# A change to a kernel

A Trainium2 kernel in Tile for eight cores. Each change is traced through the code before it is run; then its result is given, and at the end why.

## The inputs

From the reference program:

~~~python
kernel_name = 'mk_seq_postln_d1_jaxref_r4_19c1e3'
~~~

The reference program's inputs, by name, type and shape, before any split over the cores:

~~~text
L0_attn_x: bfloat16 [4, 1024, 512]
L0_attn_w_qkv: bfloat16 [512, 6144]
L0_attn_w_o: bfloat16 [2048, 512]
L0_ffn_router_w: bfloat16 [32, 512]
L0_ffn_e_bias: bfloat16 [32]
L0_ffn_W_gate: bfloat16 [32, 512, 256]
L0_ffn_W_up: bfloat16 [32, 512, 256]
L0_ffn_W_down: bfloat16 [32, 256, 512]
L0_ffn_shared_gate: bfloat16 [512, 512]
L0_ffn_shared_up: bfloat16 [512, 512]
L0_ffn_shared_down: bfloat16 [512, 512]
~~~

## The kernel

This version passes the check below. Parts that the changes do not touch are left out, as marked.

~~~python
import numpy as np
import ml_dtypes
import concourse.bass as bass
import concourse.tile as tile
from concourse import mybir
_N_CORES = 8
F32 = mybir.dt.float32
BF = mybir.dt.bfloat16
I32 = mybir.dt.int32
U32 = mybir.dt.uint32
ALU = mybir.AluOpType
ACT = mybir.ActivationFunctionType
AX = mybir.AxisListType
GROUPS = [list(range(8))]
ALL8 = ("core_a", "core_b", "hbm")
B, S, D = 4, 1024, 512
NH, DH = 16, 128
E, K, I = 32, 4, 256
CAP = 160
SCALE_QK = 1.0 / float(np.sqrt(np.float32(DH)))
def input_shard_spec():
    return {
        "L0_ffn_W_gate": (ALL8, None, None),
        "L0_ffn_W_up": (ALL8, None, None),
        "L0_ffn_W_down": (ALL8, None, None),
    }
def _consts():
# ... lines 28 to 31 left out
    c["upper"] = (t[:, None] <= t[None, :]).astype(np.float32).astype(bf)
    pb, pj, pr = t // 32, (t % 32) // 8, t % 8
    blk = pb * 8 + pr
    c["tri"] = ((pj[:, None] == pj[None, :]) & (blk[:, None] < blk[None, :])).astype(np.float32).astype(bf)
    sl = np.arange(640)
# ... lines 37 to 40 left out
    c["iota32"] = np.tile(np.arange(32, dtype=np.float32), (128, 1))
# ... lines 42 to 45 left out
    c["iota128"] = np.tile(np.arange(128, dtype=np.float32), (128, 1)).astype(bf)
    c["jrow"] = np.repeat((pj[:, None] == np.arange(4)[None, :]).astype(np.float32), 128, 1).astype(bf)
    c["pidx"] = np.arange(128, dtype=np.float32)[:, None]
    c["cbase"] = np.tile((e // 4 * 128).astype(np.float32), (128, 1))
# ... lines 50 to 66 left out
def _weave(main, *fills):
    for step, _ in enumerate(main):
        for start, per, g in fills:
            if step >= start:
                for _ in range(per):
                    next(g, None)
def _drain(*gens):
    live = list(gens)
    while live:
        for g in list(live):
            try:
                next(g)
            except StopIteration:
                live.remove(g)
def _seq(*parts):
    for p in parts:
        if callable(p):
            p = p()
        if p is not None and hasattr(p, "__next__"):
            yield from p
        else:
            yield
def _wait(n):
    for _ in range(n):
        yield
def kernel(tc: tile.TileContext, ins: dict, outs: list) -> None:
# ... lines 93 to 102 left out
    x1_dram = nc.dram_tensor("x1_all", [B * S, D], BF)
    y_dram = [nc.dram_tensor(f"y_all{i}", [E * CAP, D], BF) for i in range(3)]
    from contextlib import ExitStack
    with ExitStack() as st:
        cp = st.enter_context(tc.tile_pool(name="const", bufs=1))
        wp = st.enter_context(tc.tile_pool(name="wts", bufs=1))
        big = st.enter_context(tc.tile_pool(name="big", bufs=1))
        sm = st.enter_context(tc.tile_pool(name="small", bufs=2))
        keep = st.enter_context(tc.tile_pool(name="keep", bufs=1))
        psS = st.enter_context(tc.tile_pool(name="psS", bufs=2, space=bass.MemoryType.PSUM))
        psO = st.enter_context(tc.tile_pool(name="psO", bufs=1, space=bass.MemoryType.PSUM))
        psM = st.enter_context(tc.tile_pool(name="psM", bufs=2, space=bass.MemoryType.PSUM))
        def pipeline(slow):
            def cload(name, shape, dt, src=None):
                t = cp.tile(shape, dt, name="c_" + name)
                nc.sync.dma_start(out=t[:], in_=cd[name][:, :] if src is None else src)
                return t
            ident = cload("ident", [128, 128], BF)
            xn0 = big.tile([128, 8, D], BF, name="xn", tag="xn", bufs=2)
# ... lines 122 to 124 left out
            wq_sb = wp.tile([128, 4, 2, 256], BF, name="wq_sb")
# ... lines 126 to 128 left out
            xown = keep.tile([128, B, D], BF, name="xown")
            nc.scalar.dma_start(out=xown[:], in_=x[:, bass.ds(pid_act * 128, 128), :].rearrange("b p d -> p b d"))
            ones1 = cload("ones1", [128, 1], F32)
            wv_sb = big.tile([128, 4, 2048], BF, name="wv_sb", tag="wvx", bufs=1)
# ... lines 133 to 135 left out
            wo_sb = wp.tile([128, 16, D], BF, name="wo_sb")
# ... lines 137 to 139 left out
            rwn = big.tile([32, D], BF, name="rwn", tag="pr", bufs=8)
# ... lines 141 to 143 left out
            ebb = cp.tile([128, 32], BF, name="ebb")
            nc.sync.dma_start(out=ebb[:], in_=eb.rearrange("(o e) -> o e", o=1).broadcast_to([128, 32]))
            mhalf = cp.tile([128, 1], F32, name="mhalf")
# ... lines 147 to 160 left out
            rwT = wp.tile([128, 4, 32], BF, name="rwT")
            def load_router():
                ps = psM.tile([128, 4, 32], BF, name="pm")
                for c in range(4):
                    nc.tensor.transpose(ps[:, c, :], rwn[:, c * 128:(c + 1) * 128], ident[:32, :32])
                nc.vector.tensor_copy(rwT[:], ps[:])
            def load_T(w, name, dst):
                n = big.tile([128, 4, 512], BF, name="wnat", tag="xn", bufs=2)
                nc.sync.dma_start(out=n[:], in_=w.rearrange("(c p) d -> p c d", p=128))
                t = wp.tile([128, 4, 512], BF, name=name)
                dst.append(t)
                yield from _wait(6)
                for dk in range(4):
                    p = psM.tile([128, 512], BF, name="pm")
                    for ik in range(4):
                        nc.tensor.transpose(p[:, ik * 128:(ik + 1) * 128], n[:, ik, dk * 128:(dk + 1) * 128], ident[:])
                    nc.vector.tensor_copy(t[:, dk, :], p[:])
                    yield
            wd_sb = wp.tile([128, 4, 2, 512], BF, name="wd_sb")
            def load_experts():
                wgu = big.tile([128, 2, 4, 4, 256], BF, name="wgu", tag="wvx", bufs=1)
                wg_sb, wu_sb = wgu[:, 0], wgu[:, 1]
                for j in range(4):
                    nc.sync.dma_start(out=wg_sb[:, j], in_=wg[j].rearrange("(c p) i -> p c i", p=128))
                    nc.sync.dma_start(out=wu_sb[:, j], in_=wu[j].rearrange("(c p) i -> p c i", p=128))
                    nc.sync.dma_start(out=wd_sb[:, j], in_=wd[j].rearrange("(c p) d -> p c d", p=128))
                return wg_sb, wu_sb
            carry = [keep.tile([32, 1], F32, name=f"carry{b}") for b in range(B + 1)]
            nc.vector.memset(carry[0][:], 0.0)
            dtab = keep.tile([128, 128], BF, name="dtab")
            nc.vector.memset(dtab[:], 0.0)
            wts_k, row_k, x1s_k = [], [], []
            xTs = [big.tile([128, 8, 4, 128], BF, name="xT", bufs=2) for b in range(1)]
            def ev(i):
                return nc.vector.tensor_copy if i % 2 else nc.scalar.copy
            def transpose_x0():
                xT = xTs[0]
                for n in range(8):
                    p = psM.tile([128, 512], BF, name="pm")
                    for c in range(4):
                        nc.tensor.transpose(p[:, c * 128:(c + 1) * 128], xn0[:, n, c * 128:(c + 1) * 128], ident[:])
                    ev(n)(xT[:, n, :, :], p[:].rearrange("p (c t) -> p c t", c=4))
            xoT = keep.tile([128, B, 4, 128], BF, name="xoT")
            def transpose_own():
                for b in range(B):
                    p = psM.tile([128, 512], BF, name="pm")
                    for c in range(4):
                        nc.tensor.transpose(p[:, c * 128:(c + 1) * 128], xown[:, b, c * 128:(c + 1) * 128], ident[:])
                    nc.vector.tensor_copy(xoT[:, b, :, :], p[:].rearrange("p (c t) -> p c t", c=4))
            def gather_xT(b):
                xT = big.tile([128, 8, 4, 128], BF, name="xT", bufs=2)
                xTs.append(xT)
                with tc.collective(replica_groups=GROUPS, stream="x", shared_outs=[xT[:]], sems=1) as cc:
                    (s,) = cc.sems
                    inc = cc.remote_dma_broadcast_einops(xT[:], xoT[:, b], remote_sem=s, repeat="R p c f -> S p R c f")
                    cc.wait_inc(s, inc, acquire=[xT[:]])
            vT = big.tile([128, B, 2, 8, 128], F32, name="vT", bufs=1)
            def project_v():
                for c16 in range(16):
                    r, h = c16 // 2, c16 % 2
                    p = psM.tile([128, 512], F32, name="pm")
                    for c in range(4):
                        nc.tensor.matmul(p[:].rearrange("p (b t) -> p b t", b=B), wv_sb[:, c, c16 * 128:(c16 + 1) * 128],
                                         xoT[:, :, c, :], start=(c == 0), stop=(c == 3))
                    ev(c16)(vT[:, :, h, r, :], p[:].rearrange("p (b t) -> p b t", b=B))
                    yield
            qks = {}
            def project(b):
                xT = xTs[b]
                qks[b] = {}
                for h in range(2):
                    for s2 in (1, 0):
                        t = qks[b][h, s2] = big.tile([128, S], BF, name="qk", bufs=8)
                        for half in range(2):
                            p = psM.tile([128, 512], F32, name="pm")
# ... lines 236 to 243 left out
            def scores(b, h, qt):
                p = psS.tile([128, S], F32, name="S")
                for half in range(2):
                    nc.tensor.matmul(p[:, half * 512:(half + 1) * 512], qks[b][h, 0][:, qt * 128:(qt + 1) * 128],
                                     qks[b][h, 1][:, half * 512:(half + 1) * 512], start=True, stop=True)
                return p
            accs = []
            c4s, rsums = {}, {}
            def attend(b):
                c4 = c4s[b] = big.tile([128, 8, 4], BF, name="c4", bufs=2)
                rs = sm.tile([128, 2, 8], F32, name="rsum")
                rb = sm.tile([128, 2, 8], BF, name="rb")
                prs, cps = {}, {}
                def colsum(h, qt):
                    if qt == 0:
                        cps[h] = psO.tile([128, 8, 8], F32, name="cps")
                    for kt in range(8):
                        nc.tensor.matmul(cps[h][:, qt, kt:kt + 1], prs[h, qt][:, kt * 128:(kt + 1) * 128],
                                         rb[:, h, qt:qt + 1], start=True, stop=True)
                    if qt == 7:
                        cs = sm.tile([128, 8], F32, name="cs")
                        nc.vector.reduce_sum(cs[:], cps[h][:].rearrange("p q k -> p k q"), axis=AX.X)
                        nc.vector.tensor_copy(c4[:, :, h], cs[:])
                        nc.vector.tensor_tensor(c4[:, :, 2 + h], cs[:], c4[:, :, h], op=ALU.subtract)
                def recip(h, qt):
                    with nc.allow_low_precision(reason="the reciprocal row sums are matmul operands"):
                        nc.vector.reciprocal(rb[:, h, qt:qt + 1], rs[:, h, qt:qt + 1])
                steps = [(h, qt) for h in range(2) for qt in range(8)]
                LAG = 4
                for i, (h, qt) in enumerate(steps):
                    p = scores(b, h, qt)
                    pr = prs[h, qt] = big.tile([128, S], BF, name="pr", tag="pr", bufs=8)
                    if slow:
                        m = sm.tile([128, 1], F32, name="slow_m")
                        nc.vector.reduce_max(m[:], p[:], axis=AX.X)
                        nm = sm.tile([128, 1], F32, name="slow_nm")
                        nc.vector.tensor_scalar(nm[:], m[:], -SCALE_QK, None, op0=ALU.mult)
                        nc.scalar.activation(pr[:], p[:], ACT.Exp, bias=nm[:], scale=SCALE_QK, accum_out=rs[:, h, qt:qt + 1])
                    else:
                        nc.scalar.activation(pr[:], p[:], ACT.Exp, scale=SCALE_QK, accum_out=rs[:, h, qt:qt + 1])
                    if i >= LAG:
                        colsum(*steps[i - LAG])
                    if i >= 2:
                        recip(*steps[i - 2])
                    yield
                for i in range(LAG):
                    if i < 2:
                        recip(*steps[14 + i])
                    colsum(*steps[16 - LAG + i])
                rsums[b] = rs
            def count_safe(b):
                rs = rsums[b]
                ok = sm.tile([128, 16], F32, name="ok")
                ok2 = sm.tile([128, 16], F32, name="ok2")
                cnt = sm.tile([128, 1], F32, name="okc")
                rf = rs[:].rearrange("p h q -> p (h q)")
                nc.vector.tensor_scalar(ok[:], rf, float(2.0 ** -60), None, op0=ALU.is_ge)
                nc.vector.scalar_tensor_tensor(ok2[:], rf, float(2.0 ** 60), ok[:], op0=ALU.is_le, op1=ALU.mult,
                                               accum_out=cnt[:])
                acc = keep.tile([128, 4], F32, name=f"okacc{b}")
                if b == 0:
                    nc.vector.tensor_copy(acc[:], cnt[:].broadcast_to([128, 4]))
                else:
                    nc.vector.tensor_tensor(acc[:], accs[b - 1][:], cnt[:].broadcast_to([128, 4]), op=ALU.add)
                accs.append(acc)
            def exchange_c(b):
                c4 = c4s[b]
                p = psM.tile([4, 8, 128], BF, name="pm")
                for kt in range(8):
                    nc.tensor.transpose(p[:, kt, :], c4[:, kt, :], ident[:])
                cs = sm.tile([4, 8, 128], BF, name="csend", bufs=1)
                nc.vector.tensor_copy(cs[:, 0:4], p[:, 0:4])
                nc.scalar.copy(cs[:, 4:8], p[:, 4:8])
                crecv = sm.tile([4, 8, 128], BF, name="crecv")
                with tc.collective(replica_groups=GROUPS, stream="c", shared_outs=[crecv[:]], sems=1) as cc:
                    (s,) = cc.sems
                    inc = cc.remote_dma_broadcast_einops(crecv[:], cs[:], remote_sem=s, rearrange="R p S f -> S p R f")
                    cc.wait_inc(s, inc, acquire=[crecv[:]])
                crs[b] = crecv
            def exchange_flags():
                pf = psM.tile([4, 1], F32, name="pm")
                nc.tensor.matmul(pf[:], accs[3][:], ones1[:], start=True, stop=True)
                fs = sm.tile([4, 8, 8], BF, name="fsend", bufs=1)
                nc.vector.tensor_scalar(fs[:], pf[:].unsqueeze(2).broadcast_to([4, 8, 8]), 2048.0 * B - 0.5, None, op0=ALU.is_lt)
                frecv = sm.tile([4, 8, 8], BF, name="frecv", bufs=1)
                with tc.collective(replica_groups=GROUPS, stream="c", shared_outs=[frecv[:]], sems=1) as cc:
                    (s,) = cc.sems
                    inc = cc.remote_dma_broadcast_einops(frecv[:], fs[:], remote_sem=s, rearrange="R p S f -> S p R f")
                    cc.wait_inc(s, inc, acquire=[frecv[:]])
                return frecv
            def layernorm_stats(t):
                stt = sm.tile([128, 6], F32, name="bnst")
                nc.vector.bn_stats(stt[:], t)
                mv = sm.tile([128, 2], F32, name="bnmv")
                nc.vector.bn_aggr(mv[:], stt[:])
                ve = sm.tile([128, 1], F32, name="bnve")
                nc.vector.tensor_scalar(ve[:], mv[:, 1:2], 1e-5, None, op0=ALU.add)
                y = sm.tile([128, 1], F32, name="bny")
                sh = sm.tile([128, 1], I32, name="bnsh")
                nc.vector.tensor_scalar(sh[:], ve[:].bitcast(I32), 1, None, op0=ALU.logical_shift_right)
                nc.vector.tensor_scalar(y[:].bitcast(I32), sh[:], -1.0, float(0x5F3759DF), op0=ALU.mult, op1=ALU.add)
                for c in (3.0, 12.0, 768.0):
                    z = sm.tile([128, 1], F32, name="bnz")
                    nc.vector.scalar_tensor_tensor(z[:], y[:], ve[:], y[:], op0=ALU.mult, op1=ALU.mult)
                    y2 = sm.tile([128, 1], F32, name="bny")
                    nc.vector.scalar_tensor_tensor(y2[:], z[:], c, y[:], op0=ALU.subtract, op1=ALU.mult)
                    y = y2
                rs = sm.tile([128, 1], F32, name="bnrs")
                nc.vector.tensor_scalar(rs[:], y[:], -1.0 / 8192.0, None, op0=ALU.mult)
                return mv, rs
            def tokens(b):
                while b not in crs:
                    yield
                crecv = crs[b]
                vc = [big.tile([128, 8, 128], BF, name="vc", tag="pr", bufs=8) for _ in range(2)]
                pa = psO.tile([128, 512], F32, name="pa")
                for i in range(5):
                    if i < 4:
                        h, half = i // 2, i % 2
                        p = psM.tile([128, 4, 128], F32, name="pm")
                        nc.tensor.matmul(p[:], hsel[:, h, :], crecv[:, half * 4:(half + 1) * 4, :], start=True, stop=True)
                        nc.vector.tensor_tensor(vc[h][:, half * 4:(half + 1) * 4, :], p[:], vT[:, b, h, half * 4:(half + 1) * 4, :], op=ALU.mult)
                    if i >= 1:
                        h, half = (i - 1) // 2, (i - 1) % 2
                        for r in range(half * 4, half * 4 + 4):
                            nc.tensor.matmul(pa[:], vc[h][:, r, :], wo_sb[:, 2 * r + h, :],
                                             start=(i == 1 and r == 0), stop=(i == 4 and r == 7))
                    yield
                t = sm.tile([128, D], F32, name="tsum", bufs=1)
                nc.vector.tensor_tensor(t[:], pa[:], xown[:, b, :], op=ALU.add)
                mv, rs = layernorm_stats(t[:])
                nmr = sm.tile([128, 1], F32, name="x1nmr", bufs=1)
                nc.vector.scalar_tensor_tensor(nmr[:], mv[:, 0:1], -1.0, rs[:], op0=ALU.mult, op1=ALU.mult)
                x1h = sm.tile([128, D], BF, name="x1h")
                nc.scalar.activation(x1h[:], t[:], ACT.Identity, bias=nmr[:], scale=rs[:])
                x1 = keep.tile([128, D], F32, name=f"x1s{b}")
                nc.vector.tensor_scalar(x1[:], t[:], mv[:, 0:1], rs[:], op0=ALU.subtract, op1=ALU.mult)
                x1l = sm.tile([128, D], BF, name="x1l", bufs=1)
                nc.vector.tensor_tensor(x1l[:], x1[:], x1h[:], op=ALU.subtract)
                yield from _wait(lat["ln"])
                p = psM.tile([128, 8, 128], BF, name="pm")
                for c in range(4):
                    nc.tensor.transpose(p[:, c, :], x1h[:, c * 128:(c + 1) * 128], ident[:])
                for c in range(4):
                    nc.tensor.transpose(p[:, 4 + c, :], x1l[:, c * 128:(c + 1) * 128], ident[:])
                exchange_x1(b, dict(x1h=x1h))
                x1T = keep.tile([128, 4, 128], BF, name=f"x1T{b}")
                nc.vector.tensor_copy(x1T[:], p[:, 0:4, :])
                x1lT = sm.tile([128, 4, 128], BF, name="x1lT", bufs=1)
                nc.scalar.copy(x1lT[:], p[:, 4:8, :])
                yield from _wait(1)
                pl = psM.tile([128, 32], F32, name="pm")
                for c in range(8):
                    nc.tensor.matmul(pl[:], (x1T if c < 4 else x1lT)[:, c % 4, :], rwT[:, c % 4, :], start=(c == 0), stop=(c == 7))
                yield
                ex = sm.tile([128, 32], F32, name="r_ex")
                nc.scalar.activation(ex[:], pl[:], ACT.Exp, scale=-1.0)
                nc.vector.tensor_scalar(ex[:], ex[:], 1.0, None, op0=ALU.add)
                sc0 = sm.tile([128, 32], F32, name="r_sc0")
                nc.vector.reciprocal(sc0[:], ex[:])
                sc = sm.tile([128, 32], F32, name="r_sc")
                nc.vector.tensor_tensor(sc[:], sc0[:], ebb[:], op=ALU.add)
                v4 = sc[:].rearrange("p (g c) -> p g c", c=4)
                pr6 = sm.tile([128, 8, 6], F32, name="r_p6", bufs=1)
                nc.vector.tensor_tensor(pr6[:, :, 0:3], v4[:, :, 0:3], v4[:, :, 1:4], op=ALU.add)
                nc.vector.tensor_tensor(pr6[:, :, 3:5], v4[:, :, 0:2], v4[:, :, 2:4], op=ALU.add)
                nc.vector.tensor_tensor(pr6[:, :, 5], v4[:, :, 0], v4[:, :, 3], op=ALU.add)
                gs = sm.tile([128, 8], F32, name="r_gs")
                nc.vector.reduce_max(gs[:], pr6[:], axis=AX.X)
                yield
                g8 = sm.tile([128, 8], F32, name="r_g8")
                gi = sm.tile([128, 8], U32, name="r_gi")
                nc.vector.max(g8[:], gs[:])
                nc.vector.max_index(gi[:], g8[:], gs[:])
                g3 = sm.tile([128, 8, 3], F32, name="r_g3", bufs=1)
                nc.vector.tensor_tensor(g3[:], iota32[:, 0:8].unsqueeze(2).broadcast_to([128, 8, 3]),
                                        gi[:, 0:3].unsqueeze(1).broadcast_to([128, 8, 3]), op=ALU.is_equal)
                gm = sm.tile([128, 8], F32, name="r_gm")
                nc.vector.reduce_sum(gm[:], g3[:], axis=AX.X)
                mk = sm.tile([128, 32], F32, name="r_mk")
                nc.vector.tensor_tensor(mk[:].rearrange("p (g c) -> p g c", c=4), sc[:].rearrange("p (g c) -> p g c", c=4),
                                        gm[:].unsqueeze(2).broadcast_to([128, 8, 4]), op=ALU.mult)
                yield
                m8 = sm.tile([128, 8], F32, name="r_m8")
                mi = sm.tile([128, 8], U32, name="r_mi")
                nc.vector.max(m8[:], mk[:])
                nc.vector.max_index(mi[:], m8[:], mk[:])
                oh = keep.tile([128, 4, 32], BF, name=f"oh{b}")
                nc.vector.tensor_tensor(oh[:], iota32[:].unsqueeze(1).broadcast_to([128, 4, 32]),
                                        mi[:, 0:4].unsqueeze(2).broadcast_to([128, 4, 32]), op=ALU.is_equal)
                yield from _wait(lat["r"])
                pc = psM.tile([32, 128], F32, name="pm")
                for k in range(4):
                    nc.tensor.matmul(pc[:], oh[:, k, :], upper[:], start=(k == 0), stop=(k == 3))
                cT = sm.tile([32, 128], BF, name="cT")
                nc.vector.tensor_copy(cT[:], pc[:])
                tk = tks[b] = dict(x1h=x1h, cT=cT, oh=oh, x1s=x1, x1T=x1T)
                calls[b] = exchange_tok(b, tk)
                yield
                ei = keep.tile([128, 4], F32, name=f"ei{b}")
                nc.vector.tensor_copy(ei[:], mi[:, 0:4])
                tk["ei"] = ei
                ow = sm.tile([128, 4, 32], F32, name="r_ow", bufs=1)
                nc.vector.tensor_tensor(ow[:], oh[:], sc0[:].unsqueeze(1).broadcast_to([128, 4, 32]), op=ALU.mult)
                w4 = sm.tile([128, 4], F32, name="r_w4")
                nc.vector.reduce_sum(w4[:], ow[:], axis=AX.X)
                wsum = sm.tile([128, 1], F32, name="r_ws")
                nc.vector.reduce_sum(wsum[:], w4[:], axis=AX.X)
                nc.vector.tensor_scalar(wsum[:], wsum[:], 1e-20, None, op0=ALU.add)
                wr = sm.tile([128, 1], F32, name="r_wr")
                nc.vector.reciprocal(wr[:], wsum[:])
                wk = keep.tile([128, 4], F32, name=f"wk{b}")
                nc.vector.tensor_scalar(wk[:], w4[:], wr[:], 2.5, op0=ALU.mult, op1=ALU.mult)
                tk["wk"] = wk
                yield
            def shared(b):
                tk = tks[b]
                sgT, suT, sdT = shT
                x1T = tk["x1T"]
                h = big.tile([128, 4, 128], BF, name="sh_h", tag="pr", bufs=8)
                for ik in range(4):
                    pg = psM.tile([128, 2, 128], F32, name="pm")
                    for c in range(4):
                        nc.tensor.matmul(pg[:, 0, :], sgT[:, c, ik * 128:(ik + 1) * 128], x1T[:, c, :], start=(c == 0), stop=(c == 3))
                    for c in range(4):
                        nc.tensor.matmul(pg[:, 1, :], suT[:, c, ik * 128:(ik + 1) * 128], x1T[:, c, :], start=(c == 0), stop=(c == 3))
                    th = sm.tile([128, 128], F32, name="sh_th", bufs=1)
                    nc.scalar.activation(th[:], pg[:, 0, :], ACT.Tanh, scale=0.5)
                    tg = sm.tile([128, 128], F32, name="sh_tg", bufs=1)
                    nc.vector.scalar_tensor_tensor(tg[:], th[:], 1.0, pg[:, 0, :], op0=ALU.add, op1=ALU.mult)
                    nc.vector.scalar_tensor_tensor(h[:, ik, :], tg[:], 0.5, pg[:, 1, :], op0=ALU.mult, op1=ALU.mult)
                    yield
                yield
                pd = psM.tile([128, 512], F32, name="pm")
                for ik in range(4):
                    nc.tensor.matmul(pd[:], h[:, ik, :], sdT[:, ik, :], start=(ik == 0), stop=(ik == 3))
                nc.vector.tensor_tensor(tk["x1s"][:], pd[:], tk["x1s"][:], op=ALU.add)
                yield
            def exchange_tok(b, tk):
                call = big.tile([32, 8, 128], BF, name="call", bufs=2)
                with tc.collective(replica_groups=GROUPS, stream="t", shared_outs=[call[:]], sems=1) as cc:
                    (s,) = cc.sems
                    inc = cc.remote_dma_broadcast_einops(call[:], tk["cT"][:], remote_sem=s, repeat="R p f -> S p R f")
                    cc.wait_inc(s, inc, acquire=[call[:]])
                return call
            def exchange_x1(b, tk):
                xv = x1_dram[b * S:(b + 1) * S, :].rearrange("(r p) d -> p r d", p=128)
                with tc.collective(replica_groups=GROUPS, stream="v", shared_outs=[xv], sems=1) as cc:
                    (s,) = cc.sems
                    inc = cc.remote_dma_broadcast_einops(xv, tk["x1h"][:], remote_sem=s, repeat="R p f -> S p R f")
                    cc.wait_inc(s, inc, acquire=[xv])
            def positions(b):
                tk, call = tks[b], calls[b]
                p = psM.tile([128, 128], F32, name="pm")
                for r in range(8):
                    nc.tensor.matmul(p[32 * b:32 * b + 32, :], sel[:, r, :], call[:, r, :], start=(r == 0), stop=(r == 7),
                                     tile_position=(0, 32 * b))
                nc.vector.tensor_copy(dtab[32 * b:32 * b + 32, :], p[32 * b:32 * b + 32, :])
                placed.add(b)
            def rows(b):
                tk, call = tks[b], calls[b]
                cnt = call[:, :, 127]
                tmp = sm.tile([32, 8], F32, name="p_tmp")
                pf = sm.tile([32, 1], F32, name="p_pf")
                tot = sm.tile([32, 1], F32, name="p_tot")
# ... lines 509 to 514 left out
                dg = sm.tile([32, 32], BF, name="p_dg")
                nc.vector.tensor_scalar(dg[:], ident[:32, :32], pf[:], None, op0=ALU.mult)
                yield
                pp = psM.tile([128, 64], F32, name="pm")
# ... lines 519 to 522 left out
                if compact:
                    st = sm.tile([32, 1], F32, name="p_st", bufs=1)
                    nc.vector.tensor_scalar(st[:], carry[b][:], float(CAP), None, op0=ALU.min)
                    new = sm.tile([32, 1], BF, name="p_new", bufs=1)
                    nc.vector.scalar_tensor_tensor(new[:], carry[b + 1][:], float(CAP), st[:], op0=ALU.min, op1=ALU.subtract)
                    pb = psM.tile([32, 1], F32, name="pm")
                    nc.tensor.matmul(pb[:], slte[:], new[:], start=True, stop=True)
                    off = sm.tile([32, 1], F32, name="p_off", bufs=1)
                    nc.vector.tensor_tensor(off[:], pb[:], st[:], op=ALU.subtract)
                    ov = sm.tile([32, 1], F32, name="p_ov", bufs=1)
                    nc.vector.tensor_tensor(ov[:], pb[:], new[:], op=ALU.add)
                    ovb = sm.tile([32, 1], BF, name="p_ovb", bufs=1)
                    nc.vector.tensor_scalar(ovb[:], ov[:], 128.5, None, op0=ALU.is_gt)
                    dg2 = sm.tile([32, 32], BF, name="p_dg2", bufs=1)
                    nc.vector.tensor_scalar(dg2[:], ident[:32, :32], off[:], None, op0=ALU.mult)
                    nc.tensor.matmul(pp[:, 32:64], ones32[:], dg2[:], start=True, stop=True)
                    po = psM.tile([1, 1], F32, name="pm")
                    nc.tensor.matmul(po[:], ovb[:], ones32[:, 0:1], start=True, stop=True)
                    tk["over"] = sm.tile([1, 1], F32, name="p_over")
                    nc.vector.tensor_copy(tk["over"][:], po[:])
                pm = sm.tile([128, 4, 32], F32, name="p_pm", bufs=1)
                nc.vector.tensor_tensor(pm[:], tk["oh"][:], pp[:, 0:32].unsqueeze(1).broadcast_to([128, 4, 32]), op=ALU.mult)
                p4 = sm.tile([128, 4], F32, name="p_p4")
                nc.vector.reduce_sum(p4[:], pm[:], axis=AX.X)
                wv = keep.tile([128, 4], F32, name=f"wv{b}")
                nc.vector.scalar_tensor_tensor(wv[:], p4[:], float(CAP), tk["wk"][:], op0=ALU.is_le, op1=ALU.mult)
                rowf = sm.tile([128, 4], F32, name="p_rowf")
                if compact:
                    ob = sm.tile([128, 32], F32, name="p_ob", bufs=1)
# ... lines 552 to 558 left out
                row = keep.tile([128, 4], I32, name=f"row{b}")
# ... lines 560 to 563 left out
            def experts(batches, ydst):
# ... lines 565 to 567 left out
                pe = psM.tile([128, 1], F32, name="pm")
                nc.tensor.matmul(pe[:hi, :], tri[:hi, :hi], dtab[:hi, 127:128], start=True, stop=True)
                ex = sm.tile([128, 1], F32, name="e_ex")
                nc.vector.tensor_copy(ex[lo:hi], pe[lo:hi])
                en = sm.tile([128, 1], F32, name="e_en")
                nc.vector.tensor_tensor(en[lo:hi], ex[lo:hi], dtab[lo:hi, 127:128], op=ALU.add)
                dp = sm.tile([128, 129], BF, name="e_dp")
                nc.vector.tensor_scalar(dp[lo:hi, 0:128], dtab[lo:hi, :], ex[lo:hi], 200.0, op0=ALU.add, op1=ALU.min)
                nc.vector.tensor_copy(dp[lo:hi, 128:129], basec[lo:hi])
                ge = big.tile([128, 640], BF, name="e_ge", tag="pr", bufs=8)
                nc.vector.tensor_scalar(ge[lo:hi], stab[lo:hi], ex[lo:hi], None, op0=ALU.is_ge)
                ohs = big.tile([128, 640], BF, name="e_oh", tag="pr", bufs=8)
                nc.vector.scalar_tensor_tensor(ohs[lo:hi], stab[lo:hi], en[lo:hi], ge[lo:hi], op0=ALU.is_lt, op1=ALU.mult)
                yield
                idx = sm.tile([128, 5], I32, name="e_idx")
                xg = big.tile([128, 5, D], BF, name="xg", tag="xn", bufs=2)
                for i in range(5):
                    pg = psM.tile([128, 132], F32, name="pm")
                    nc.tensor.matmul(pg[:, 0:129], ohs[lo:hi, i * 128:(i + 1) * 128], dp[lo:hi, :], start=True, stop=True)
                    le = sm.tile([128, 128], F32, name="e_le", bufs=1)
                    ct = sm.tile([128, 1], F32, name="e_ct")
# ... lines 589 to 592 left out
                for i in range(5):
                    nc.gpsimd.indirect_dma_start(out=xg[:, i, :], out_offset=None, in_=x1_dram[:, :],
                                                 in_offset=bass.IndirectOffsetOnAxis(ap=idx[:, i:i + 1], axis=0))
                yield from _wait(lat["g"])
                xgT = big.tile([128, 4, 640], BF, name="xgT", tag="xn", bufs=2)
                for i in range(5):
                    yield
                    pt = psM.tile([128, 512], BF, name="pm")
# ... lines 601 to 603 left out
                for j in range(4):
                    yield
                    sl = slice(j * CAP, (j + 1) * CAP)
                    p = psS.tile([128, 2, 512], F32, name="S")
# ... lines 608 to 615 left out
                    th = big.tile([128, 2, CAP], F32, name="e_th", tag="pr", bufs=8)
                    nc.scalar.activation(th[:], pG, ACT.Tanh, scale=0.5)
                    tg = big.tile([128, 2, CAP], F32, name="e_tg", tag="pr", bufs=8)
                    nc.vector.scalar_tensor_tensor(tg[:], th[:], 1.0, pG, op0=ALU.add, op1=ALU.mult)
                    hh = big.tile([128, 2, CAP], BF, name="e_h", tag="pr", bufs=8)
                    nc.vector.scalar_tensor_tensor(hh[:], tg[:], 0.5, pU, op0=ALU.mult, op1=ALU.mult)
                    yield
                    ysb = big.tile([80, 2, D], BF, name="ysb", tag="qk", bufs=8)
                    for c in range(2):
                        py = psM.tile([80, D], F32, name="pm")
# ... lines 626 to 636 left out
            def experts_last(b, ydst):
# ... lines 638 to 640 left out
                pe = psM.tile([128, 1], F32, name="pm")
                nc.tensor.matmul(pe[:hi, :], tri[:hi, :hi], dtab[:hi, 127:128], start=True, stop=True)
                en = sm.tile([128, 1], F32, name="e_en")
                nc.vector.tensor_tensor(en[lo:hi], pe[lo:hi], dtab[lo:hi, 127:128], op=ALU.add)
                ex = sm.tile([128, 1], F32, name="e_ex")
                nc.vector.tensor_scalar(ex[lo:hi], pe[lo:hi], float(CAP), None, op0=ALU.min)
                ln = sm.tile([128, 1], BF, name="e_ln", bufs=1)
                nc.vector.scalar_tensor_tensor(ln[lo:hi], en[lo:hi], float(CAP), ex[lo:hi], op0=ALU.min, op1=ALU.subtract)
                pc = psM.tile([128, 1], F32, name="pm")
                nc.tensor.matmul(pc[:], slt[lo:hi, :], ln[lo:hi, :], start=True, stop=True)
                cs = sm.tile([128, 1], F32, name="e_cs", bufs=1)
                nc.vector.tensor_copy(cs[lo:hi], pc[lo:hi])
                ce = sm.tile([128, 1], F32, name="e_ce", bufs=1)
                nc.vector.tensor_tensor(ce[lo:hi], pc[lo:hi], ln[lo:hi], op=ALU.add)
                ge = sm.tile([128, 128], BF, name="e_ge1", bufs=1)
                nc.vector.tensor_scalar(ge[lo:hi], iota128[lo:hi], cs[lo:hi], None, op0=ALU.is_ge)
                oh = sm.tile([128, 128], BF, name="e_oh1", bufs=1)
                nc.vector.scalar_tensor_tensor(oh[lo:hi], iota128[lo:hi], ce[lo:hi], ge[lo:hi], op0=ALU.is_lt, op1=ALU.mult)
                dp = sm.tile([128, 129], BF, name="e_dp")
                nc.vector.tensor_scalar(dp[lo:hi, 0:128], dtab[lo:hi, :], cs[lo:hi], 255.0, op0=ALU.add, op1=ALU.min)
                nc.vector.tensor_copy(dp[lo:hi, 128:129], basec[lo:hi])
                pg = psM.tile([128, 132], F32, name="pm")
                nc.tensor.matmul(pg[:, 0:129], oh[lo:hi, :], dp[lo:hi, :], start=True, stop=True)
                le = sm.tile([128, 128], F32, name="e_le", bufs=1)
                ct = sm.tile([128, 1], F32, name="e_ct")
                nc.vector.tensor_scalar(le[:], pg[:, 0:128], pidx[:], None, op0=ALU.is_le, op1=ALU.add, accum_out=ct[:])
                idx = sm.tile([128, 1], I32, name="e_idx1", bufs=1)
                nc.vector.tensor_tensor(idx[:], ct[:], pg[:, 128:129], op=ALU.add)
                nc.vector.tensor_scalar(idx[:], idx[:], 0, B * S - 1, op0=ALU.max, op1=ALU.min)
                xg = big.tile([128, D], BF, name="xg1", tag="pr", bufs=8)
                nc.gpsimd.indirect_dma_start(out=xg[:], out_offset=None, in_=x1_dram[:, :],
                                             in_offset=bass.IndirectOffsetOnAxis(ap=idx[:, 0:1], axis=0))
                pk = psM.tile([128, 4, 128], F32, name="pm")
                for j in range(4):
                    nc.tensor.matmul(pk[:, j, :], jrow[lo:hi, j, :], oh[lo:hi, :], start=True, stop=True)
                mask = sm.tile([128, 4, 128], BF, name="e_mask", bufs=1)
                nc.scalar.copy(mask[:], pk[:])
                yield from _wait(lat["g"])
                pt = psM.tile([128, 512], BF, name="pm")
                for c in range(4):
                    nc.tensor.transpose(pt[:, c * 128:(c + 1) * 128], xg[:, c * 128:(c + 1) * 128], ident[:])
                xgT = big.tile([128, 4, 128], BF, name="xgT1", tag="pr", bufs=8)
                nc.vector.tensor_copy(xgT[:], pt[:].rearrange("p (c t) -> p c t", c=4))
                py = psO.tile([128, D], F32, name="cps")
                hs = []
                def down(j):
                    for it in range(2):
                        nc.tensor.matmul(py[:], hs[j][:, it, :], wd_sb[:, j, it, :], start=(j == 0 and it == 0), stop=(j == 3 and it == 1))
                for j in range(4):
                    p = psS.tile([128, 2, 4, 128], F32, name="S")
                    for u in range(2):
                        w = (wg_sb, wu_sb)[u]
                        for it in range(2):
                            for c in range(4):
                                nc.tensor.matmul(p[:, u, it, :], w[:, j, c, it * 128:(it + 1) * 128], xgT[:, c, :], start=(c == 0), stop=(c == 3))
                    if j > 0:
                        down(j - 1)
                    th = big.tile([128, 2, 128], F32, name="e_th", tag="pr", bufs=8)
                    nc.scalar.activation(th[:], p[:, 0, 0:2, :], ACT.Tanh, scale=0.5)
                    tg = big.tile([128, 2, 128], F32, name="e_tg", tag="pr", bufs=8)
                    nc.vector.scalar_tensor_tensor(tg[:], th[:], 1.0, p[:, 0, 0:2, :], op0=ALU.add, op1=ALU.mult)
                    nc.vector.scalar_tensor_tensor(tg[:], tg[:], 0.5, p[:, 1, 0:2, :], op0=ALU.mult, op1=ALU.mult)
                    hh = big.tile([128, 2, 128], BF, name="e_h", tag="pr", bufs=8)
                    nc.vector.tensor_tensor(hh[:], tg[:], mask[:, j, :].unsqueeze(1).broadcast_to([128, 2, 128]), op=ALU.mult)
                    hs.append(hh)
                    yield
                down(3)
                ysb = sm.tile([128, D], BF, name="ysb1", bufs=1)
                nc.vector.tensor_copy(ysb[:], py[:])
                yv = ydst[0:1024, :].rearrange("(r p) d -> p r d", r=8)
                with tc.collective(replica_groups=GROUPS, stream="y", shared_outs=[yv], sems=1) as cc:
                    (s,) = cc.sems
                    inc = cc.remote_dma_broadcast_einops(yv, ysb[:], remote_sem=s, repeat="R p f -> S p R f")
                    cc.wait_inc(s, inc, acquire=[yv])
                ready.add(id(ydst))
                yield
            def finish(b, ysrc):
                while id(ysrc) not in ready:
                    yield
                tk = tks[b]
                ygs = []
                for k in range(4):
                    yg = big.tile([128, D], BF, name="yg", tag="qk", bufs=8)
                    nc.gpsimd.indirect_dma_start(out=yg[:], out_offset=None, in_=ysrc[:, :],
                                                 in_offset=bass.IndirectOffsetOnAxis(ap=tk["row"][:, k:k + 1], axis=0))
                    ygs.append(yg)
                yield from _wait(lat["g"])
                pa = psM.tile([128, D], F32, name="pm")
                for k in range(4):
                    dw = sm.tile([128, 128], BF, name="dw", bufs=4)
                    nc.vector.tensor_scalar(dw[:], ident[:], tk["wv"][:, k:k + 1], None, op0=ALU.mult)
                    nc.tensor.matmul(pa[:], dw[:], ygs[k][:], start=(k == 0), stop=(k == 3))
                t2 = sm.tile([128, D], F32, name="tsum", bufs=1)
                nc.vector.tensor_tensor(t2[:], pa[:], tk["x1s"][:], op=ALU.add)
                mv, rs = layernorm_stats(t2[:])
                yield
                y = big.tile([128, D], BF, name="yfin", tag="pr", bufs=8)
                nc.vector.tensor_scalar(y[:], t2[:], mv[:, 0:1], rs[:], op0=ALU.subtract, op1=ALU.mult)
                every = big.tile([128, 8, D], BF, name="every", tag="xT", bufs=2)
                with tc.collective(replica_groups=GROUPS, stream="o", shared_outs=[every[:]], sems=1) as cc:
                    (s,) = cc.sems
                    inc = cc.remote_dma_broadcast_einops(every[:], y[:], remote_sem=s, repeat="R p f -> S p R f")
                    cc.wait_inc(s, inc, acquire=[every[:]])
                nc.sync.dma_start(out=out[b].rearrange("(r p) d -> p r d", p=128), in_=every[:])
            lat = dict(ln=6, g=5, r=2)
            tks, crs, calls, shT = {}, {}, {}, []
            placed, ready = set(), set()
            eng = {mybir.EngineType.PE, mybir.EngineType.Activation, mybir.EngineType.DVE, mybir.EngineType.Pool}
            def new_slots(b, ydst):
                return experts([b], ydst) if slow else experts_last(b, ydst)
            def adv(g, n=1):
                for _ in range(n):
                    next(g, None)
            with tc.manual_schedule(engines=eng):
                transpose_x0()
                p0 = project(0)
                adv(p0, 8)
                transpose_own()
                gather_xT(1)
                pv, p1 = project_v(), project(1)
                _weave(attend(0), (0, 2, p0), (4, 1, pv), (8, 1, pv), (8, 1, p1))
                _drain(pv, p1)
                exq = lambda b: _seq(_wait(1), lambda: exchange_c(b), lambda: count_safe(b))
                load_router()
                gather_xT(2)
                wg_sb, wu_sb = load_experts()
                p2, e0, t0 = project(2), exq(0), tokens(0)
                _weave(attend(1), (0, 1, p2), (0, 1, e0), (5, 2, t0))
                _drain(p2)
                gather_xT(3)
                p3, e1 = project(3), exq(1)
                lt = _seq(load_T(sg, "sgT", shT), load_T(su, "suT", shT), load_T(sd, "sdT", shT))
                s1 = _seq(lambda: positions(0), lambda: rows(0), tokens(1))
                _weave(attend(2), (0, 1, p3), (0, 1, e1), (0, 1, t0), (0, 1, lt), (4, 2, s1))
                _drain(p3, lt)
                e2, t2 = exq(2), tokens(2)
                full = _seq(s1, _wait(1), lambda: positions(1), lambda: experts([0, 1], y_dram[0]))
                sh0 = shared(0)
                _weave(attend(3), (0, 1, e2), (0, 1, full), (6, 2, t2), (6, 1, full), (14, 1, sh0))
                exchange_c(3)
                lat.update(ln=1, g=1, r=1)
                rest = _seq(lambda: positions(2), lambda: new_slots(2, y_dram[1]), lambda: rows(2))
                chain = _seq(tokens(3), lambda: positions(3), lambda: new_slots(3, y_dram[2]))
                sh1, sh2, sh3, r1 = shared(1), shared(2), shared(3), rows(1)
                f0, f1, f2, f3 = [finish(b, y_dram[max(0, b - 1)]) for b in range(B)]
                if slow:
                    _drain(full)
                    _drain(t2)
                    _drain(r1)
                    _drain(rest)
                    _drain(chain)
                    _drain(sh0)
                    _drain(sh1)
                    count_safe(3)
                    frecv = exchange_flags()
                else:
                    for g, n in ((t2, 30), (full, 6), (rest, 2), (full, 6), (chain, 5), (full, 30), (chain, 1),
                                 (rest, 2), (chain, 1), (rest, 1), (chain, 1), (rest, 1), (chain, 1), (rest, 1), (chain, 1), (sh0, 2), (chain, 1),
                                 (sh0, 4), (chain, 1), (r1, 5), (f0, 1), (rest, 2), (sh1, 2), (chain, 2),
                                 (f0, 1), (sh1, 2), (chain, 1), (f0, 1), (f1, 1), (sh1, 2), (f2, 1), (chain, 1), (f1, 1), (chain, 1), (f1, 1), (chain, 3), (sh2, 4), (rows(3), 5)):
                        if n:
                            adv(g, n)
                        else:
                            g()
                    count_safe(3)
                    frecv = exchange_flags()
                    _drain(full, chain, rest, sh0, sh1)
                _drain(f0)
                _drain(f1)
                _drain(sh2)
                _drain(f2)
                if slow:
                    _drain(rows(3))
                _drain(sh3)
                _drain(f3)
                fl = sm.tile([1, 1], F32, name="fl")
                nc.vector.reduce_sum(fl[:], frecv[0:1, :, 0], axis=AX.X)
                for b in range(2, B):
                    if "over" in tks[b]:
                        nc.vector.tensor_tensor(fl[:], fl[:], tks[b]["over"][:], op=ALU.add)
                flag = sm.tile([1, 1], I32, name="flag")
                nc.vector.tensor_copy(flag[:], fl[:])
            return flag
        flag = pipeline(False)
        unsafe = nc.values_load(flag[0:1, 0:1], min_val=0, max_val=128)
        with tc.If(unsafe > 0):
            pipeline(True)
~~~

## The check

Each version is built for the chip and then run in the instruction-level simulator with its race detector on. The run must end, and the outputs must be finite and agree with the reference within bounds. A version can fail by a data race, a semaphore race, a deadlock, NaN or inf, wrong values, a read of memory that it has not written, or a refusal by the build. The simulator fills memory that was never written with NaN and refuses most reads of bytes that still belong to an earlier tile. Tile gives a tile its slot at its first write; tiles of one tag take their slots in the order in which the code first writes them, while other ready work may be reordered; a deadlock over slots is found when the kernel is built.

## Change 1, to the kernel above

~~~diff
--- before.py
+++ after.py
@@ -348,6 +348,8 @@
                     y2 = sm.tile([128, 1], F32, name="bny")
                     nc.vector.scalar_tensor_tensor(y2[:], z[:], c, y[:], op0=ALU.subtract, op1=ALU.mult)
                     y = y2
+                    if c < 700.0:
+                        yield
                 rs = sm.tile([128, 1], F32, name="bnrs")
                 nc.vector.tensor_scalar(rs[:], y[:], -1.0 / 8192.0, None, op0=ALU.mult)
                 return mv, rs
@@ -371,7 +373,8 @@
                     yield
                 t = sm.tile([128, D], F32, name="tsum", bufs=1)
                 nc.vector.tensor_tensor(t[:], pa[:], xown[:, b, :], op=ALU.add)
-                mv, rs = layernorm_stats(t[:])
+                mv, rs = yield from layernorm_stats(t[:])
+                yield from _wait(lat["ln"])
                 nmr = sm.tile([128, 1], F32, name="x1nmr", bufs=1)
                 nc.vector.scalar_tensor_tensor(nmr[:], mv[:, 0:1], -1.0, rs[:], op0=ALU.mult, op1=ALU.mult)
                 x1h = sm.tile([128, D], BF, name="x1h")
@@ -380,7 +383,7 @@
                 nc.vector.tensor_scalar(x1[:], t[:], mv[:, 0:1], rs[:], op0=ALU.subtract, op1=ALU.mult)
                 x1l = sm.tile([128, D], BF, name="x1l", bufs=1)
                 nc.vector.tensor_tensor(x1l[:], x1[:], x1h[:], op=ALU.subtract)
-                yield from _wait(lat["ln"])
+                yield from _wait(lat["l2"])
                 p = psM.tile([128, 8, 128], BF, name="pm")
                 for c in range(4):
                     nc.tensor.transpose(p[:, c, :], x1h[:, c * 128:(c + 1) * 128], ident[:])
@@ -732,7 +735,7 @@
                     nc.tensor.matmul(pa[:], dw[:], ygs[k][:], start=(k == 0), stop=(k == 3))
                 t2 = sm.tile([128, D], F32, name="tsum", bufs=1)
                 nc.vector.tensor_tensor(t2[:], pa[:], tk["x1s"][:], op=ALU.add)
-                mv, rs = layernorm_stats(t2[:])
+                mv, rs = yield from layernorm_stats(t2[:])
                 yield
                 y = big.tile([128, D], BF, name="yfin", tag="pr", bufs=8)
                 nc.vector.tensor_scalar(y[:], t2[:], mv[:, 0:1], rs[:], op0=ALU.subtract, op1=ALU.mult)
@@ -742,7 +745,7 @@
                     inc = cc.remote_dma_broadcast_einops(every[:], y[:], remote_sem=s, repeat="R p f -> S p R f")
                     cc.wait_inc(s, inc, acquire=[every[:]])
                 nc.sync.dma_start(out=out[b].rearrange("(r p) d -> p r d", p=128), in_=every[:])
-            lat = dict(ln=6, g=5, r=2)
+            lat = dict(ln=2, l2=3, g=5, r=2)
             tks, crs, calls, shT = {}, {}, {}, []
             placed, ready = set(), set()
             eng = {mybir.EngineType.PE, mybir.EngineType.Activation, mybir.EngineType.DVE, mybir.EngineType.Pool}
@@ -778,7 +781,7 @@
                 sh0 = shared(0)
                 _weave(attend(3), (0, 1, e2), (0, 1, full), (6, 2, t2), (6, 1, full), (14, 1, sh0))
                 exchange_c(3)
-                lat.update(ln=1, g=1, r=1)
+                lat.update(ln=1, l2=1, g=1, r=1)
                 rest = _seq(lambda: positions(2), lambda: new_slots(2, y_dram[1]), lambda: rows(2))
                 chain = _seq(tokens(3), lambda: positions(3), lambda: new_slots(3, y_dram[2]))
                 sh1, sh2, sh3, r1 = shared(1), shared(2), shared(3), rows(1)
@@ -794,8 +797,8 @@
                     count_safe(3)
                     frecv = exchange_flags()
                 else:
-                    for g, n in ((t2, 30), (full, 6), (rest, 2), (full, 6), (chain, 5), (full, 30), (chain, 1),
-                                 (rest, 2), (chain, 1), (rest, 1), (chain, 1), (rest, 1), (chain, 1), (rest, 1), (chain, 1), (sh0, 2), (chain, 1),
+                    for g, n in ((t2, 30), (full, 6), (rest, 2), (full, 6), (chain, 5), (full, 30), (chain, 3),
+                                 (rest, 2), (chain, 2), (rest, 1), (chain, 1), (rest, 1), (chain, 1), (rest, 1), (chain, 1), (sh0, 2), (chain, 1),
                                  (sh0, 4), (chain, 1), (r1, 5), (f0, 1), (rest, 2), (sh1, 2), (chain, 2),
                                  (f0, 1), (sh1, 2), (chain, 1), (f0, 1), (f1, 1), (sh1, 2), (f2, 1), (chain, 1), (f1, 1), (chain, 1), (f1, 1), (chain, 3), (sh2, 4), (rows(3), 5)):
                         if n:
~~~

### Trace

1. The diff, hunk by hunk.
 - `layernorm_stats`: a `yield` after the trips with c = 3.0 and 12.0. It becomes a generator. Tags `bnst`, `bnmv`, `bnve`, `bny`, `bnsh`, `bnz`, `bnrs` (pool `small`, 2 slots each) may now live across yields.
 - `tokens`: `yield from layernorm_stats`, then `_wait(lat["ln"])` before `nmr`. `t` (tag `tsum`, `bufs=1`) now lives across yields.
 - `tokens`: the later wait uses `lat["l2"]`.
 - `finish`: `yield from layernorm_stats(t2[:])`; `t2` has tag `tsum`, `bufs=1`.
 - `lat` gains `l2=3` and `ln` becomes 2; the later update sets both to 1.
 - The advance list: one `(chain, 1)` becomes 3 and the next becomes 2. Entries for f0, f1 and f2 are unaltered.
 No shape, bank, semaphore or operand changes.

2. New names and return value. `lat["l2"]` is defined in `dict(ln=2, l2=3, g=5, r=2)`, before any generator runs. Both callers use `yield from`, so `mv, rs` receive the returned tuple. No third caller is printed. The added yields create no instructions, so operand legality is unchanged. Only the order in which instructions are emitted can change.

3. tokens(0): does it finish before `positions(0)` reads `tks[0]`? With ln=2, l2=3, r=2 the advances are:
 - 1 to 5, the loop;
 - 6, `tsum` and the c=3 trip;
 - 7, the c=12 trip;
 - 8, the last trip and the first ln yield; 9, the second;
 - 10, `nmr` to `x1l`; 11 and 12, the rest of l2;
 - 13, transposes; 14, `pl`; 15 and 16, router;
 - 17, `oh`; 18, r; 19, `tks`/`calls`; 20, `wk`.
 `attend(1)` yields 16 times. `(5, 2, t0)` runs at steps 5 to 15, giving 22 advances. `e0` sets `crs[0]` at step 1, so no advance is lost in the `while b not in crs` loop. tokens(0) ends inside `attend(1)`, before `s1` starts in `attend(2)`.

4. tokens(1) inside `s1`: `(4, 2, s1)` gives 24 advances. One goes to `positions(0)`, a few to `rows(0)` (partly left out), then tokens(1) gets the rest. Any remainder is consumed first by `full = _seq(s1, _wait(1), ...)`, so `positions(1)` still follows `calls[1]`. Could its `tsum` overlap another? t0 is finished, and t2 starts only at step 6 of `attend(3)`, after six more advances of `full`. The printed parts leave ample room for tokens(1) to be past its advance 10, the last read of `t`, before then.

5. tokens(2): `(6, 2, t2)` gives 20 advances at steps 6 to 15, and `crs[2]` is set at step 1. Twenty advances reach the `wk` yield exactly. `(t2, 30)` then only exhausts it. `experts` and `shared` as printed use no `tsum` or `bn*` tag, so nothing collides in that stretch.

6. tokens(3) with ln=l2=r=1:
 - 6 and 7, the stats trips;
 - 8, last trip and ln;
 - 9, `nmr` to `x1l`;
 - 10, transposes; 11, `pl`; 12 and 13, router;
 - 14, `oh`; 15, `calls[3]`; 16, `wk`; 17, `positions(3)`.
 Before the change the transposes came at advance 7 and `positions(3)` at 14, so three extra advances are needed. The list adds two and one. `(chain, 3)` covers 6 to 8, `(chain, 2)` covers 9 and 10, and `(chain, 2)` after `(rest, 2), (sh1, 2)` covers 16 and 17. Between 8 and 9 only `(rest, 2)` runs, that is `positions(2)` and the start of `experts_last`, neither of which uses `tsum` or `bn*`. The chain side is compensated.

7. finish: are its two extra yields compensated as well? At late time `lat["g"]` is 1. The advances of one `finish`, once its source is ready, are now:
 - 1: four gathers, then the `_wait` yield;
 - 2: `pa`, `t2` written into `tsum`, bn stats, c=3 trip, yield;
 - 3: c=12 trip, yield;
 - 4: last trip, `rs`, then the plain `yield`;
 - 5: `y` from `t2`, the exchange, end.
 Previously 2 did all the stats and 3 wrote `y`. The list holds three `(f0, 1)` entries, which formerly completed f0. Now f0 stops after advance 3, with `nc.vector.tensor_scalar(y[:], t2[:], mv[:, 0:1], rs[:], ...)` not yet emitted.

8. What follows the third `(f0, 1)`? The list reads `(f0, 1), (f1, 1), (sh1, 2), (f2, 1), (chain, 1), (f1, 1), (chain, 1), (f1, 1)`. No further f0 entry occurs; the next is `_drain(f0)` after the list. f1 has source `y_dram[max(0, 0)]`, the same buffer as f0. Its first advance gathers. Its second emits `nc.vector.tensor_tensor(t2[:], pa[:], tk["x1s"][:], op=ALU.add)` into a new `tsum` tile.

9. Could the two be kept apart by an unready source? `ready.add` for `y_dram[0]` is in the left-out tail of `experts`. `full` has had 26 advances in `attend(3)` and 6 + 6 + 30 more before the first `(f0, 1)`. The printed waits of `experts` are one yield, at most five for g, five transpose yields and two for each of four j, about 19. So `full` is exhausted, and f0 and f1 both spend their first listed advance on gathers.

10. The slot. `tsum` has `bufs=1`. f1's `t2` takes its slot at its first write, which needs f0's `t2` released. That release depends on all readers of f0's tile, including the `tensor_scalar` into `y`. That reader is emitted only in `_drain(f0)`, later on the Vector engine. `tc.manual_schedule(engines=eng)` includes `EngineType.DVE`, so Vector instructions keep code order. The Trainium skill's TensorE page, in its queue depths, states that this engine's queue is strict FIFO. f1's add therefore waits for an instruction behind it on its own queue: a cycle.

11. `bny` in the same stretch: f0 still holds the `y` from its c=12 trip, and f1 needs at least two `bny` tiles from two slots, the second or third of which would also wait on f0. This is a second cycle of the same kind, met after the first.

12. The slow branch drains f0, then f1, then f2 in sequence, so it has no overlap. It does not help, because `pipeline(False)` is built first and contains the cycle.

13. Weighing: the tokens side is consistent, while the finish side gained two yields with no list entries for them. The wait of f1's `tsum` write for f0's later read is fixed by code order and does not depend on timing. Being a slot cycle, it should show when the kernel is built, before any value or race can be checked. The forecast is a deadlock.

Verdict before the run: it deadlocks (chance of passing: 4 in 100).

### Result

The version deadlocked.

~~~text
concourse.bass_interp.DeadlockException: Deadlock detected!
Tile tsum_3144 (needed by I-3145, InstTensorTensor from kernel.py::737) is waiting for a slot of tag 'tsum' (without tag= or offset=, a tile's tag is its name) of pool 'small' (bufs=1); all of that tag's slots are held by tsum_2973.
If the tiles on a line above must be live at the same time, raise bufs= for their tag or give some of them another tag.
Core 0, ins I-3147, InstBNStats from kernel.py::336 deadlocked waiting for instruction I-3145, InstTensorTensor from kernel.py::737 to complete in instruction I-3147
Core 0, ins I-3149, InstBNStatsAggregate from kernel.py::338 deadlocked waiting for instruction I-3147, InstBNStats from kernel.py::336 to complete in instruction I-3149
Core 0, ins I-3151, InstTensorScalarPtr from kernel.py::340 deadlocked waiting for instruction I-3149, InstBNStatsAggregate from kernel.py::338 to complete in instruction I-3151
Core 0, ins I-3154, InstTensorScalarPtr from kernel.py::343 deadlocked waiting for instruction I-3151, InstTensorScalarPtr from kernel.py::340 to complete in instruction I-3154
Core 0, ins I-3155, InstTensorScalarPtr from kernel.py::344 deadlocked waiting for instruction I-3154, InstTensorScalarPtr from kernel.py::343 to complete in instruction I-3155
Core 0, ins I-3157, InstTensorScalarPtr from kernel.py::347 deadlocked waiting for instruction I-3155, InstTensorScalarPtr from kernel.py::344 to complete in instruction I-3157
Core 0, ins I-3157, InstTensorScalarPtr from kernel.py::347 deadlocked waiting for instruction I-3151, InstTensorScalarPtr from kernel.py::340 to complete in instruction I-3157
Core 0, ins I-3159, InstTensorScalarPtr from kernel.py::349 deadlocked waiting for instruction I-3157, InstTensorScalarPtr from kernel.py::347 to complete in instruction I-3159
Core 0, ins I-3159, InstTensorScalarPtr from kernel.py::349 deadlocked waiting for instruction I-3155, InstTensorScalarPtr from kernel.py::344 to complete in instruction I-3159
[cut]
~~~

## Trying a fix

Steps 7, 8 and 10 found it: tsum_3144 is f1's `t2`, written by I-3145 at kernel.py::737, and tsum_2973 is f0's, in the only slot. The repair must give f0 five advances, and likewise f1, whose list entries fall short by two.

~~~diff
--- before.py
+++ after.py
@@ -801,5 +801,5 @@
                                  (rest, 2), (chain, 2), (rest, 1), (chain, 1), (rest, 1), (chain, 1), (rest, 1), (chain, 1), (sh0, 2), (chain, 1),
                                  (sh0, 4), (chain, 1), (r1, 5), (f0, 1), (rest, 2), (sh1, 2), (chain, 2),
-                                 (f0, 1), (sh1, 2), (chain, 1), (f0, 1), (f1, 1), (sh1, 2), (f2, 1), (chain, 1), (f1, 1), (chain, 1), (f1, 1), (chain, 3), (sh2, 4), (rows(3), 5)):
+                                 (f0, 1), (sh1, 2), (chain, 1), (f0, 3), (f1, 1), (sh1, 2), (f2, 1), (chain, 1), (f1, 1), (chain, 1), (f1, 3), (chain, 3), (sh2, 4), (rows(3), 5)):
                         if n:
                             adv(g, n)
~~~

f0 now emits its last trip and the read of `t2` into `y` before f1 writes its `tsum`, and f1 is complete before `_drain(f2)`. Between their split trips only `sh1` and `chain` run, which by then use neither `tsum` nor a `bn*` tag. No space is added, and `yfin` and `every` return to their former places. A fault after the blocked instruction could still be hidden, in the later instructions or the slow branch, but the printed lines show none. Chance of passing: 90 in 100.

The patched version passed the check.

The run confirms that the reported cycle is gone; the patched version was not run on a chip. The patch cures the fault for the check by emitting f0's read of `t2` before f1's write. "The repair must give f0 five advances" is too strong: another tag for `t2`, with more slots for `bny`, is another possible repair. It gives up the split between the later trips of f0, and of f1. f1's extra entries were not tested alone; `_drain(f1)` would have finished it.

## Why change 1 failed

A tile in a tag with `bufs=1` must have its last reader ahead of the next tile's first write when both stand in one ordered queue. The rule comes from the code, `bufs=1` and the code order that `manual_schedule` keeps for `EngineType.DVE`, and the message confirms it. Before the change, three advances finished a `finish`, so f0's reader of `t2` was emitted before f1's write.

On a chip. The build stops while the instructions are being ordered, so no program exists and nothing reaches a chip.

The trace in hindsight. The forecast was right. Steps 7, 8 and 10 decided it.

Step 4 is false in "after six more advances of `full`": steps 0 to 6 give seven, because `full` precedes `t2` in the fill order. Step 6 is false in "`positions(2)` and the start of `experts_last`": those ran in the earlier `(rest, 2)`. The pair between chain advances 8 and 9 runs the j = 0 and j = 1 trips, as far as printed lines show. Step 1 lists too many tags as possibly live across the new yields: the last readers of `bnst`, `bnsh` and `bnz` tiles are emitted before the next yield. None of these changes the finding.

Steps 4 and 9 lean on partly left-out `rows` and `experts`; the result supports step 9's claim that f0 and f1 were ready. Step 11's `bny` cycle was never reached by a run: the failing version stopped first at `tsum`, and the patched version finishes f0 before f1 writes a `bny` tile.

To carry over. When yields are added inside a helper of hand-advanced generators, recount the advances of every caller, and check for each tag that no generator writes a new tile while all of the tag's slots are held by tiles whose last readers stand behind that write in an ordered queue.
